# A change to a kernel

A Trainium2 kernel in raw Bass. Each change is traced through the code before it is run; then its result is given, and at the end why.

## The inputs

From the reference program:

~~~python
kernel_name = 'mk_flamingo_gated_d2_seqx_r4_6a0ac6'
~~~

The reference program's inputs, by name, type and shape:

~~~text
x: float32 [8, 512, 256]
ctx_1024: float32 [8, 512, 256]
mask_Bx1xS2_if1: int32 [8, 1, 512]
g_xattn: float32 [2]
g_ffn: float32 [2]
L0_xattn_wq: float32 [256, 256]
L0_xattn_bq: float32 [256]
L0_xattn_wk: float32 [256, 256]
L0_xattn_bk: float32 [256]
L0_xattn_wv: float32 [256, 256]
L0_xattn_bv: float32 [256]
L0_xattn_wo: float32 [256, 256]
L0_xattn_bo: float32 [256]
L0_ffn_wg: float32 [256, 8]
L0_ffn_fc1_w: float32 [8, 1024, 256]
L0_ffn_fc1_b: float32 [8, 1024]
L0_ffn_fc2_w: float32 [8, 1024, 256]
L0_ffn_fc2_b: float32 [8, 256]
L0_ffn_ln_gamma: float32 [256]
L0_ffn_ln_beta: float32 [256]
L1_xattn_q_map: float32 [256, 256]
L1_xattn_k_map: float32 [256, 256]
L1_xattn_v_map: float32 [256, 256]
L1_xattn_output_map: float32 [256, 256]
L1_ffn_weight: float32 [256, 256]
L1_ffn_bias: float32 [256]
~~~

## The kernel

This version passes the check below. Parts that the changes do not touch are left out, as marked.

~~~python
from contextlib import ExitStack
import concourse.bass as bass
# ... lines 3 to 8 stand in the diff
ALU = mybir.AluOpType
AX = mybir.AxisListType
ds = bass.ds
P = 128
B, SEQ, D = 8, 512, 256
TPB = SEQ // P
NT = B * TPB
N = B * SEQ
KD = D // P
H, DH = 16, 16
G, HG = 4, 4
E, FF = 8, 1024
KF = FF // P
CAP = 2 * int(1.25 * ((N + E - 1) // E))
ZROWS = E * CAP // (P * B)
CHUNK = 256
NCH = CAP // CHUNK
VW = DH + 1
Q_PARTS = (0, 1, 2, 0, 1, 0)
K_PARTS = (0, 0, 0, 1, 1, 2)
PARTS_ROWS = 6 * DH
MAX_ROWS = PARTS_ROWS + 3
ALL_ROWS = MAX_ROWS + 3
FP8_MAX = 448.0
class Shared:
    pass
def need(e, sem, value):
    if not isinstance(value, int) or value > 0:
        e.wait_ge(sem, value)
def rounds(e, lag, lead=0):
    def run(body):
        first, last = (lag + 2) // 2, (B - lead) // 2
# ... lines 41 to 63 left out
class Chain:
    def __init__(self, sem, per=0):
        self.sem, self.per, self.base, self.k = sem, per, 0, 0
# ... lines 67 to 70 left out
    def did(self, ins):
        ins.then_inc(self.sem, 1)
        self.k += 1
        return self.k
    def wait(self, eng, k=None):
        k = self.k if k is None else k
        need(eng, self.sem, self.i * self.per + k)
def build(nc, a, out, stop=99):
    ctx = ExitStack()
    with ctx:
        S = Shared()
        S.nc, S.a, S.out, S.w = nc, a, out, {}
        S.sem = lambda name: ctx.enter_context(nc.semaphore(name))
        S.stage_sems, S.sems_ctx = [], ExitStack()
        S.gates = S.sem("gates")
        def sb(name, shape, dt=F32):
            return ctx.enter_context(nc.sbuf_tensor(name, shape, dt))
        def dram(name, shape, dt=F32):
            return nc.dram_tensor(name, shape, dt).ap()
        ctx.enter_context(nc.allow_non_contiguous_dma(reason="small vectors, head-wise rows"))
        S.X = sb("X", [P, NT, D])
        S.BIG = sb("BIG", [P, NT, D])
        S.ident = sb("ident", [P, P])
        S.identb = sb("identb", [P, P], BF16)
        S.onesb = sb("onesb", [P, P], BF16)
        S.triu = sb("triu", [P, P], BF16)
        S.onesrow = sb("onesrow", [1, P])
        S.rank8 = sb("rank8", [P, E])
        S.half = sb("half", [P, TPB])
        S.tg = sb("tg", [P, 4])
        for w in ("wq0", "wk0", "wv0", "wo0", "wq1", "wk1", "wv1", "wo1"):
# ... lines 102 to 107 left out
        S.b1T = sb("b1T", [P, E * KF])
        S.idx = sb("idx", [P, 2, NT])
        S.gate = sb("gate", [P, 2, NT])
        S.logit = sb("logit", [P, NT, E])
        S.onehot = sb("onehot", [P, 2 * E, NT], BF16)
        S.row_put = sb("row_put", [P, 2, NT], I32)
        S.row_get = sb("row_get", [P, 2, NT], I32)
        S.amax = sb("amax", [P, B])
        S.qs = [dram(f"qs{l}", (3, D, N), BF16) for l in range(2)]
        S.ks = [dram(f"ks{l}", (3, D, N), BF16) for l in range(2)]
        S.vs = [dram(f"vs{l}", (N, H * VW)) for l in range(2)]
        S.extra = [dram(f"extra{l}", (6, N), BF16) for l in range(2)]
        S.disp = dram("disp", (E * CAP + 2 * N, D))
        S.ybuf = dram("ybuf", (E * CAP + P, D))
        stages = [setup, project, lambda S: attention(S, 0), route, place, recycle, experts, combine,
                  lambda S: attention(S, 1), merge, quantise]
        for n, stage in enumerate(stages):
# ... lines 125 to 127 left out
def scope(S, n):
    ctx = ExitStack()
    nc = S.nc
    return (ctx, lambda name, shape, dt=F32: ctx.enter_context(nc.sbuf_tensor(f"{n}_{name}", shape, dt)),
            lambda name, shape, dt=F32: ctx.enter_context(nc.psum_tensor(f"{n}_{name}", shape, dt)),
# ... lines 133 to 143 left out
    S.stage_sems, S.sems_ctx = [], ExitStack()
def setup(S):
    nc, a = S.nc, S.a
    ctx, sb, ps, sem = scope(S, "s")
    with ctx:
        raw = [sb(f"raw{j}", [P, KD, D]) for j in range(4)]
        b1raw = sb("b1raw", [E * KF, P])
# ... lines 151 to 156 left out
        pw = [ps(f"pw{j}", [P, KD, KD, P]) for j in range(4)]
        pb = ps("pb", [P, E * KF])
        ld_raw, ld, ld_mask, ld_g = sem("ld_raw"), sem("ld"), sem("ld_mask"), sem("ld_g")
        zs, id0, idd, tr, ev, vc, st = sem("zs"), sem("id0"), sem("idd"), sem("tr"), sem("ev"), sem("vc"), sem("st")
        with nc.Block() as block:
            @block.sync
            def _(e):
                for j, w in enumerate(("L0_xattn_wq", "L0_xattn_wk", "L0_xattn_wv", "L0_xattn_wo")):
# ... lines 165 to 167 left out
                e.dma_start(gl[:, 0:2], a["g_xattn"].rearrange("(o n) -> o n", o=1).broadcast_to([P, 2])).then_inc(ld_g, 16)
                e.dma_start(gl[:, 2:4], a["g_ffn"].rearrange("(o n) -> o n", o=1).broadcast_to([P, 2])).then_inc(ld_g, 16)
                n = 0
                for w, src in (("wq1", "L1_xattn_q_map"), ("wk1", "L1_xattn_k_map"),
                               ("wv1", "L1_xattn_v_map"), ("wo1", "L1_xattn_output_map"), ("wg", "L0_ffn_wg")):
                    e.dma_start(S.w[w][:, :, :], a[src].rearrange("(k p) o -> p k o", p=P)).then_inc(ld, 16)
                    n += 1
                for w, src in (("bq", "L0_xattn_bq"), ("bk", "L0_xattn_bk")):
                    e.dma_start(S.w[w][:, :], a[src].rearrange("(k p) -> p k", p=P)).then_inc(ld, 16)
                    n += 1
                for w, src in (("bv_b", "L0_xattn_bv"), ("bo_b", "L0_xattn_bo"), ("gamma_b", "L0_ffn_ln_gamma"),
                               ("beta_b", "L0_ffn_ln_beta"), ("fb_b", "L1_ffn_bias")):
                    e.dma_start(S.w[w][:, :],
                                a[src].rearrange("(o n) -> o n", o=1).broadcast_to([P, D])).then_inc(ld, 16)
                    n += 1
                need(e, vc, 9)
                for l, rows in ((0, mparts), (1, mzero)):
                    e.dma_start(S.extra[l][0:3, :].rearrange("s (b t) -> b s t", b=B), rows[:, :, :]).then_inc(st, 16)
# ... lines 186 to 189 left out
            def _(e):
                e.memset(S.ident[:, :], 0.0).then_inc(id0, 1)
# ... lines 192 to 195 left out
                e.affine_select(out=S.ident[:, :], in_=S.ident[:, :], compare_op=ALU.not_equal, fill=1.0,
# ... lines 197 to 204 left out
            def _(e):
                need(e, idd, 5)
                need(e, ld_raw, 80)
                for j in range(4):
                    for k in range(KD):
                        for t in range(KD):
                            e.transpose(pw[j][:, k, t, :], raw[j][:, t, k * P:(k + 1) * P], S.ident[:, :]).then_inc(tr, 1)
                e.transpose(pb[:, :], b1raw[:, :], S.ident[0:E * KF, 0:E * KF]).then_inc(tr, 1)
            @block.scalar
            def _(e):
                need(e, ld_g, 32)
                e.activation(S.tg[:, :], gl[:, :], ACT.Tanh).then_inc(ev, 1)
                for j, w in enumerate(("wq0", "wk0", "wv0", "wo0")):
                    need(e, tr, 4 * j + 4)
                    e.activation(S.w[w][:, :, :], pw[j][:, :, :, :], ACT.Copy).then_inc(ev, 1)
                need(e, tr, 17)
                e.activation(S.b1T[:, :], pb[:, :], ACT.Copy).then_inc(ev, 1)
            @block.vector
            def _(e):
# ... lines 224 to 234 left out
                c.did(e.tensor_copy(S.identb[:, :], S.ident[:, :]))
def split3(e, c, src, rest, p0, p1, p2):
    c.did(e.tensor_copy(p0, src))
    c.wait(e)
    c.did(e.tensor_tensor(rest, src, p0, ALU.subtract))
# ... lines 240 to 242 left out
    c.did(e.tensor_tensor(p2, rest, p1, ALU.subtract))
class Norm:
    def __init__(self, S, sb, sem, n="", sets=2):
        self.S, self.sets = S, sets
# ... lines 247 to 252 left out
    def stats(self, e, b, j, src):
        need(e, self.agg, b * TPB)
        gate(self.S, e)
        for t in range(TPB):
            e.bn_stats(self.stats6[:, t, :], src[:, t, :]).then_inc(self.stated, 1)
# ... lines 258 to 267 left out
    def apply(self, e, b, j, src, dst):
        need(e, self.agg, (b + 1) * TPB)
        need(e, self.powed, b + 1)
        for t in range(TPB):
            e.tensor_scalar(dst[:, t, :], src[:, t, :], self.mv[j][:, t, 0:1], self.rstd[j][:, t:t + 1],
                            ALU.subtract, ALU.mult).then_inc(self.normed, 1)
    def wait(self, e, b):
        need(e, self.normed, (b + 1) * TPB)
def gate(S, e):
    e.sem_inc(S.gates, 1)
def project(S):
    nc, a = S.nc, S.a
    ctx, sb, ps, sem = scope(S, "p")
    with ctx:
# ... lines 282 to 290 left out
        full = {j: sb(f"full_{j}", [P, KD, SEQ]) for j in jobs}
        rest = {j: sb(f"rest_{j}", [P, KD, SEQ]) for j in jobs}
        parts = {j: sb(f"parts_{j}", [P, 3, KD, SEQ], BF16) for j in jobs}
# ... lines 294 to 306 left out
        w = {"k0": S.w["wk0"], "k1": S.w["wk1"], "q0": S.w["wq0"], "v0": S.w["wv0"], "v1": S.w["wv1"]}
        def load(e, b):
            need(e, trc, b)
            e.dma_start(cin[:, :, :], a["ctx_1024"][ds(b, 1), :, :].rearrange("o (t p) c -> p (o t) c", p=P)).then_inc(ld_c, 16)
            need(e, mke, b)
            e.dma_start(mi[:, :], a["mask_Bx1xS2_if1"][ds(b, 1), 0, :].broadcast_to([P, SEQ])).then_inc(ld_m, 16)
            need(e, ld_x, 16 * b)
            e.dma_start(S.X[:, ds(b * TPB, TPB), :], a["x"][ds(b, 1), :, :].rearrange("o (t p) c -> p (o t) c", p=P)).then_inc(ld_x, 16)
        def store(e, b):
            for j in ("k0", "v0", "k1", "v1", "q0"):
                if j[0] == "v":
                    l = int(j[1])
                    need(e, vev[l], b + 1)
                    e.dma_start(S.vs[l][ds(b * SEQ, SEQ), :].rearrange("(t p) c -> p t c", p=P),
                                va[l][:, :, :, :].rearrange("p t h c -> p t (h c)")).then_inc(kst[j], 16)
                else:
                    need(e, stp[j], b * P2 + P2)
                    for s in range(3):
                        e.dma_start(dst[j][s, :, ds(b * SEQ, SEQ)].rearrange("(t p) c -> p t c", p=P),
                                    parts[j][:, s, :, :]).then_inc(kst[j], 16)
        with nc.Block() as block:
# ... lines 328 to 340 left out
            def _(e):
                def product(j, b, src, out):
                    for t in range(KD):
                        for k in range(KD):
                            last = e.matmul(out[:, t, :], w[j][:, k, t * P:(t + 1) * P], src[:, k, :],
                                            start=(k == 0), stop=(k == KD - 1))
                    last.then_inc(pj[j], 1)
                def values(j, b, src):
                    for t in range(TPB):
                        for k in range(KD):
                            last = e.matmul(pV[:, t, :], src[:, k, t * P:(t + 1) * P], w[j][:, k, :],
# ... lines 352 to 387 left out
            def _(e):
                e.activation(bq4[:, :], S.w["bq"][:, :], ACT.Copy, scale=0.25).then_inc(one, 1)
                need(e, one, 2)
                def take_context(b):
                    need(e, trc, b + 1)
                    need(e, pj["v1"], b)
                    e.activation(cT[:, :, :], pT[0][:, :, :], ACT.Copy).then_inc(cte, 1)
                take_context(0)
                @loop3(e, B)
                def _(b, last):
                    def casts(j):
                        need(e, stp[j], b * P2 + FULL)
                        need(e, kst[j], 48 * b)
                        e.activation(parts[j][:, 0, :, :], full[j][:, :, :], ACT.Copy).then_inc(stp[j], 1)
                        need(e, stp[j], b * P2 + REST)
                        e.activation(parts[j][:, 1, :, :], rest[j][:, :, :], ACT.Copy).then_inc(stp[j], 1)
# ... lines 404 to 406 left out
                    for t in range(KD):
                        e.activation(full["k1"][:, t, :], pJ[0][:, t, :], ACT.Copy).then_inc(stp["k1"], 1)
# ... lines 409 to 411 left out
                    e.activation(va[1][:, :, :, 0:DH], pV.rearrange("p t (h c) -> p t h c", h=H), ACT.Copy).then_inc(vev[1], 1)
# ... lines 413 to 421 left out
            def _(e):
# ... lines 423 to 438 left out
                def _(b, last):
                    def remainders(j):
                        need(e, stp[j], b * P2 + P0)
                        e.tensor_tensor(rest[j][:, :, :], full[j][:, :, :], parts[j][:, 0, :, :], ALU.subtract).then_inc(stp[j], 1)
                        need(e, stp[j], b * P2 + P1)
                        e.tensor_tensor(parts[j][:, 2, :, :], rest[j][:, :, :], parts[j][:, 1, :, :], ALU.subtract).then_inc(stp[j], 1)
# ... lines 445 to 463 left out
def attention(S, l):
    nc = S.nc
    ctx, sb, ps, sem = scope(S, f"a{l}")
# ... lines 467 to 469 left out
    with ctx:
# ... lines 471 to 489 left out
        maxed, reduced, cut, nturned, nout = (sem(x) for x in ("maxed", "reduced", "cut", "nturned", "nout"))
# ... lines 491 to 504 left out
        with nc.Block() as block:
            @block.sync
            def _(e):
                def load(b, g):
                    at = ds(b * SEQ, SEQ)
# ... lines 510 to 536 left out
            def _(e):
                e.memset(nparts[:, :], 0.0).then_inc(cut, 1)
# ... lines 539 to 542 left out
                def parts(b, g):
                    n = b * G + g
                    need(e, reduced, (n + 1) * NMAX)
                    need(e, nturned, n)
                    need(e, cut, 4 * n + 1)
                    gate(S, e)
                    e.tensor_copy(nparts[:, 0:NMAX], nmax[g][:, :]).then_inc(cut, 1)
                    need(e, cut, 4 * n + 2)
                    e.tensor_tensor(nrest[:, :], nmax[g][:, :], nparts[:, 0:NMAX], ALU.subtract).then_inc(cut, 1)
                    need(e, cut, 4 * n + 3)
                    gate(S, e)
                    e.tensor_copy(nparts[:, NMAX:2 * NMAX], nrest[:, :]).then_inc(cut, 1)
                    need(e, cut, 4 * n + 4)
                    e.tensor_tensor(nparts[:, 2 * NMAX:3 * NMAX], nrest[:, :], nparts[:, NMAX:2 * NMAX],
                                    ALU.subtract).then_inc(cut, 1)
# ... lines 558 to 570 left out
            def _(e):
# ... lines 572 to 598 left out
                def body(e, b, g, first, last):
                    n = b * G + g
                    for s in range(SLOTS):
# ... lines 602 to 606 left out
                        for h in (2 * pair, 2 * pair + 1):
                            mm = e.matmul(pscore[s % 2][:, h % 2, :], k[g][0:ALL_ROWS, h, t * P:(t + 1) * P],
                                          q[g][0:ALL_ROWS, h, :], start=True, stop=True)
                        mm.then_inc(scored, 1)
                        if not (last and g >= G - 2):
                            b2, g2 = ahead(b, g, 2)
# ... lines 613 to 640 left out
            def _(e):
                def take_outputs(n):
                    need(e, summed, (n + 1) * TPB)
                    need(e, turned, n)
                    e.activation(osb[:, :], pout[:, :], ACT.Copy).then_inc(oout, 1)
# ... lines 646 to 658 left out
            def _(e):
                e.memset(pout[:, :], 0.0).then_inc(clear, 1)
                def reduce(b, g, js):
                    n = b * G + g
                    for j in js:
                        if j == 0:
                            need(e, cut, 4 * n - 11)
# ... lines 666 to 674 left out
                def normalise(b, g):
# ... lines 676 to 680 left out
                    e.tensor_tensor(S.BIG[:, ds(b * TPB, TPB), g * HG * DH:(g + 1) * HG * DH].rearrange("p t (h c) -> p t h c", c=DH),
                                    turn[:, :, :, 0:DH],
                                    rden[:, :, :].rearrange("p t (h o) -> p t h o", o=1).broadcast_to([P, TPB, HG, DH]),
# ... lines 684 to 702 left out
def tiles(b):
    return ds(b * TPB, TPB)
def turn(e, S, out, src):
    for k in range(KD):
        for t in range(TPB):
            last = e.transpose(out[:, k, t * P:(t + 1) * P], src[:, t, k * P:(k + 1) * P], S.ident[:, :])
# ... lines 709 to 714 left out
def over_tiles(v, n=TPB):
    return v[:, :].rearrange("p (o d) -> p o d", o=1).broadcast_to([P, n, D])
def route(S):
    nc = S.nc
    ctx, sb, ps, sem = scope(S, "r")
    with ctx:
# ... lines 721 to 726 left out
        pA, pH, pY = (ps(x, [P, KD, SEQ]) for x in ("pA", "pH", "pY"))
        pYt = pY[:, :, :].rearrange("p k (t o) -> p (k t) o", o=D)
# ... lines 729 to 731 left out
        with nc.Block() as block:
            @block.tensor
            def _(e):
# ... lines 735 to 738 left out
                def output(b):
                    need(e, ate, b + 1)
                    need(e, ybd, b)
                    apply_weight(e, pYt, attT, S.w["wo0"]).then_inc(yd, 1)
                def turn_normed(b):
                    nb.wait(e, b)
                    need(e, hte, b)
                    turn(e, S, pH, hn).then_inc(trh, 1)
# ... lines 747 to 763 left out
            def _(e):
                def stage(b):
                    need(e, tra, b)
                    gate(S, e)
                    e.activation(att[:, :, :], S.BIG[:, tiles(b), :], ACT.Copy).then_inc(staged, 1)
                def take_attention(b):
                    need(e, tra, b + 1)
                    need(e, yd, b)
                    e.activation(attT[:, :, :], pA[:, :, :], ACT.Copy).then_inc(ate, 1)
                def keep(b):
# ... lines 774 to 776 left out
                    e.activation(S.BIG[:, tiles(b), :], hn[:, :, :], ACT.Copy).then_inc(kept, 1)
                def take_normed(b):
                    need(e, trh, b + 1)
                    need(e, ld, b)
                    e.activation(hT[:, :, :], pH[:, :, :], ACT.Copy).then_inc(hte, 1)
# ... lines 782 to 819 left out
def place(S):
    nc = S.nc
    ctx, sb, ps, sem = scope(S, "l")
    SET = 2
    with ctx:
# ... lines 825 to 830 left out
        rows = [sb(f"rows{j}", [P, TPB, D]) for j in range(SET)]
        at = [sb(f"at{j}", [P, 2, TPB], I32) for j in range(SET)]
# ... lines 833 to 836 left out
        mm, sp, vc, exd, chosen = sem("mm"), sem("sp"), sem("vc"), sem("exd"), sem("chosen")
# ... lines 838 to 840 left out
        with nc.Block() as block:
            @block.tensor
            def _(e):
                need(e, chosen, 1)
                flat = S.onehot[:, :, :].rearrange("p e t -> p (e t)")
                e.matmul(pC[:, :, :].rearrange("p e t -> p (e t)"), S.triu[:, :], flat, start=True, stop=True).then_inc(mm, 1)
                e.matmul(pT[:, :, :].rearrange("p e t -> p (e t)"), S.onesb[:, :], flat, start=True, stop=True).then_inc(mm, 1)
            @block.scalar
            def _(e):
# ... lines 850 to 852 left out
                def _(i):
                    for j in range(SET):
                        need(e, put[j], 16 * 2 * TPB * i)
                        gate(S, e)
                        e.activation(rows[j][:, :, :], S.BIG[:, ds((i * SET + j) * TPB, TPB), :], ACT.Copy).then_inc(copied[j], 1)
            @block.vector
            def _(e):
                c = Chain(vc)
                c.begin(0)
                each_expert = lambda v: v.rearrange("p (t o) -> p t o", o=1).broadcast_to([P, NT, E])
                c.did(e.tensor_reduce(lmax[:, :], S.logit[:, :, :], AX.X, ALU.max))
                c.wait(e)
                c.did(e.tensor_tensor(less[:, :, :], S.logit[:, :, :], each_expert(lmax[:, :]), ALU.subtract))
# ... lines 866 to 872 left out
                for kk in range(2):
# ... lines 874 to 877 left out
                    ranks = S.rank8[:, :].rearrange("p (o x) -> p o x", o=1).broadcast_to([P, NT, E])
# ... lines 879 to 884 left out
                    ins = e.tensor_copy(S.onehot[:, kk * E:(kk + 1) * E, :].rearrange("p x t -> p t x"), is_top[:, :, :])
                    if kk == 0:
                        c.did(ins)
# ... lines 888 to 890 left out
                    else:
                        ins.then_inc(chosen, 1)
# ... lines 893 to 899 left out
                c.did(e.tensor_tensor(S.gate[:, :, :], top[:, :, :],
                                      gr[:, :].rearrange("p (o t) -> p o t", o=1).broadcast_to([P, 2, NT]), ALU.mult))
                need(e, chosen, 1)
                need(e, mm, 2)
                c.did(e.tensor_copy(tot[:, :, :], pT[:, :, :]))
                c.wait(e)
                src = tot
                for n, d in enumerate((1, 2, 4, 8, 16)):
                    dst = scan[n % 2]
                    c.did(e.tensor_tensor(dst[:, :, d:NT], src[:, :, d:NT], src[:, :, 0:NT - d], ALU.add))
                    c.did(e.tensor_copy(dst[:, :, 0:d], src[:, :, 0:d]))
                    c.wait(e)
                    src = dst
                c.did(e.tensor_tensor(loc[:, :, :], src[:, :, :], tot[:, :, :], ALU.subtract))
# ... lines 914 to 916 left out
                c.did(e.tensor_tensor(mine[:, E:2 * E, :], mine[:, E:2 * E, :],
                                      src[:, 0:E, NT - 1:NT].broadcast_to([P, E, NT]), ALU.add))
# ... lines 919 to 933 left out
                c.did(e.tensor_tensor(t3[:, :, :], t2[:, :, :], keep[:, :, :], ALU.mult))
                c.wait(e)
                c.did(e.tensor_scalar(S.row_get[:, :, :], t3[:, :, :], float(E * CAP), None, ALU.add))
                need(e, sp, 1)
                c.did(e.tensor_tensor(t4[:, :, :], pos[:, :, :], spare[:, :, :], ALU.subtract))
                c.wait(e)
                c.did(e.tensor_tensor(off[:, :, :], t4[:, :, :], keep[:, :, :], ALU.mult))
                c.wait(e)
                c.did(e.tensor_tensor(S.row_put[:, :, :], off[:, :, :], spare[:, :, :], ALU.add))
                c.wait(e)
                @loop(e, B // SET)
                def _(i):
                    for j in range(SET):
                        need(e, put[j], 16 * 2 * TPB * i)
                        e.tensor_copy(at[j][:, :, :], S.row_put[:, :, ds((i * SET + j) * TPB, TPB)]).then_inc(listed[j], 1)
            @block.gpsimd
            def _(e):
                e.iota(spare[:, :, :], pattern=[[N, 2], [P, NT]], base=E * CAP, channel_multiplier=1,
                       allow_small_or_imprecise_dtypes=True).then_inc(sp, 1)
                @loop(e, B // SET)
                def _(i):
                    for j in range(SET):
                        need(e, copied[j], i + 1)
                        need(e, listed[j], i + 1)
                        gate(S, e)
                        for kk in range(2):
                            for t in range(TPB):
                                e.indirect_dma_start(S.disp[:, :], bass.IndirectOffsetOnAxis(ap=at[j][:, kk, t:t + 1], axis=0),
                                                     rows[j][:, t, :], None).then_inc(put[j], 16)
                for j in range(SET):
                    need(e, put[j], 16 * 2 * TPB * (B // SET))
# ... lines 965 to 989 stand in the diff
                def _(i):
                    body(e, i, False)
                body(e, E // 2 - 1, True)
            return run
# ... lines 994 to 1003 stand in the diff
                    for x in range(2):
                        n = i * 2 + x
                        for ch in range(NCH):
                            m, j = n * NCH + ch, (x * NCH + ch) % 2
# ... lines 1008 to 1034 stand in the diff
                    last.then_inc(trr, 1)
                def body(e, i, last):
                    for x in range(2):
                        n = i * 2 + x
# ... lines 1039 to 1068 stand in the diff
            def _(e):
                def body(e, i, last):
                    for x in range(2):
# ... lines 1072 to 1106 stand in the diff
                    e.tensor_scalar(S.w[w][:, :], S.w[w][:, :], S.tg[:, 2:3], None, ALU.mult).then_inc(scaled, 1)
                need(e, scaled, 2)
                e.tensor_tensor(S.X[:, :, :], S.X[:, :, :], over_tiles(S.w["beta_b"], NT), ALU.add).then_inc(scaled, 1)
# ... lines 1110 to 1115 stand in the diff
                def body(e, i, last):
                    for mi in range(2 * NCH):
                        m = i * 2 * NCH + mi
                        need(e, ye, m + 1)
                        e.dma_start(S.ybuf[ds(m * CHUNK, CHUNK), :].rearrange("(t p) d -> p t d", p=P), y[mi % 2][:, :, :]
                                    ).then_inc(yst[mi % 2], 16)
                pairs(body)(e)
                for j in range(2):
                    need(e, yst[j], 16 * NCH * (E // 2))
def combine(S):
    nc = S.nc
    ctx, sb, ps, sem = scope(S, "c")
    with ctx:
        at = [sb(f"at{j}", [P, 2, TPB], I32) for j in range(2)]
        yg = [sb(f"yg{j}", [P, 2, TPB, D]) for j in range(2)]
        acc = sb("acc", [P, 2, TPB, D])
        r = sb("r", [P, TPB, D])
        hn = sb("hn", [P, TPB, D])
        hT = sb("hT", [P, KD, SEQ])
        nb1, nb2 = Norm(S, sb, sem, "1", 1), Norm(S, sb, sem, "2", 1)
        full, rest = sb("full", [P, KD, SEQ]), sb("rest", [P, KD, SEQ])
        parts = sb("parts", [P, 3, KD, SEQ], BF16)
        pH, pQ = ps("pH", [P, KD, SEQ]), ps("pQ", [P, KD, SEQ])
        got = [[sem(f"got{j}{kk}", keep=True) for kk in range(2)] for j in range(2)]
        listed, added, centred, upd, trh, hte, qd, cutq, qst = (
            sem(x) for x in ("listed", "added", "centred", "upd", "trh", "hte", "qd", "cutq", "qst"))
        ADDS = 2 * TPB
        FULL, P0, REST, P1, P2 = 1, 2, 3, 4, 5
        with nc.Block() as block:
            @block.gpsimd
            def _(e):
                def list_rows(b, j, k):
# ... lines 1148 to 1150 left out
                    e.tensor_copy(at[j][:, :, :], S.row_get[:, :, tiles(b)]).then_inc(listed, 1)
# ... lines 1152 to 1155 left out
                def gather(j, first, last):
                    for kk, t in [(n // TPB, n % TPB) for n in range(first, last)]:
                        e.indirect_dma_start(yg[j][:, kk, t, :], None, S.ybuf[:, :],
                                             bass.IndirectOffsetOnAxis(ap=at[j][:, kk, t:t + 1], axis=0)).then_inc(got[j][kk], 16)
# ... lines 1160 to 1172 left out
            def _(e):
                @rounds(e, 2)
                def _(i, j, k):
                    b = i
                    if inside(b):
                        x = S.X[:, tiles(b), :]
                        need(e, centred, b * TPB)
                        for kk in range(2):
                            need(e, got[j][kk], 16 * TPB * (k + 1))
                            for t in range(TPB):
                                e.scalar_tensor_tensor(
                                    out=acc[:, kk, t, :], in0=yg[j][:, kk, t, :], scalar=S.gate[:, kk, ds(b * TPB + t, 1)],
                                    in1=acc[:, 0, t, :] if kk else S.BIG[:, ds(b * TPB + t, 1), :].rearrange("p o d -> p (o d)"),
# ... lines 1186 to 1190 left out
                        for t in range(TPB):
                            e.scalar_tensor_tensor(out=r[:, t, :], in0=acc[:, 1, t, :], scalar=nb1.mv[0][:, t, 0:1],
                                                   in1=S.w["gamma_b"][:, :], op0=ALU.subtract, op1=ALU.mult).then_inc(centred, 1)
                    if inside(i - 2):
                        need(e, cutq, (i - 2) * P2 + P1)
                        e.tensor_tensor(parts[:, 2, :, :], rest[:, :, :], parts[:, 1, :, :], ALU.subtract).then_inc(cutq, 1)
# ... lines 1197 to 1204 left out
                    if inside(i - 1):
                        need(e, cutq, (i - 1) * P2 + P0)
                        e.tensor_tensor(rest[:, :, :], full[:, :, :], parts[:, 0, :, :], ALU.subtract).then_inc(cutq, 1)
# ... lines 1208 to 1211 left out
            def _(e):
                @loop(e, B)
                def _(b):
                    nb2.wait(e, b)
                    need(e, hte, b)
                    turn(e, S, pH, hn).then_inc(trh, 1)
# ... lines 1218 to 1225 left out
            def _(e):
                @loop(e, B)
                def _(b):
                    need(e, trh, b + 1)
                    need(e, qd, b)
                    e.activation(hT[:, :, :], pH[:, :, :], ACT.Copy).then_inc(hte, 1)
                    need(e, qd, b + 1)
                    need(e, cutq, b * P2)
                    e.activation(full[:, :, :], pQ[:, :, :], ACT.Copy, scale=0.25).then_inc(cutq, 1)
                    need(e, cutq, b * P2 + FULL)
                    need(e, qst, 48 * b)
                    e.activation(parts[:, 0, :, :], full[:, :, :], ACT.Copy).then_inc(cutq, 1)
                    need(e, cutq, b * P2 + REST)
                    e.activation(parts[:, 1, :, :], rest[:, :, :], ACT.Copy).then_inc(cutq, 1)
            @block.sync
            def _(e):
                @loop(e, B)
                def _(b):
                    need(e, cutq, (b + 1) * P2)
                    for s in range(3):
                        e.dma_start(S.qs[1][s, :, ds(b * SEQ, SEQ)].rearrange("(t p) c -> p t c", p=P),
                                    parts[:, s, :, :]).then_inc(qst, 16)
                need(e, qst, 48 * B)
def merge(S):
    nc = S.nc
    ctx, sb, ps, sem = scope(S, "m")
    with ctx:
# ... lines 1253 to 1256 left out
        pY = ps("pY", [P, TPB, D])
        staged, tra, ate, yd, upd, maxed = (sem(x) for x in ("staged", "tra", "ate", "yd", "upd", "maxed"))
        with nc.Block() as block:
            @block.tensor
            def _(e):
# ... lines 1262 to 1267 left out
                def _(b, j, k):
# ... lines 1269 to 1272 left out
                    apply_weight(e, pY, attT, S.w["wo1"]).then_inc(yd, 1)
            @block.scalar
            def _(e):
                def stage(b):
                    need(e, tra, b)
                    gate(S, e)
                    e.activation(att[:, :, :], S.BIG[:, tiles(b), :], ACT.Copy).then_inc(staged, 1)
                stage(0)
                @rounds(e, 0, 1)
                def _(b, j, k):
                    need(e, tra, b + 1)
                    need(e, yd, b)
                    e.activation(attT[:, :, :], pA[:, :, :], ACT.Copy).then_inc(ate, 1)
# ... lines 1286 to 1293 left out
            def _(e):
                @rounds(e, 1)
                def _(i, j, k):
                    if inside(i):
                        x = S.X[:, tiles(i), :]
                        need(e, yd, i + 1)
                        e.scalar_tensor_tensor(out=x, in0=pY[:, :, :], scalar=S.tg[:, 1:2], in1=x, op0=ALU.mult,
# ... lines 1301 to 1303 left out
                    if inside(i - 1):
# ... lines 1305 to 1308 left out
                        e.tensor_reduce(S.amax[:, ds(b, 1)], S.BIG[:, tiles(b), :], AX.XY, ALU.max,
                                        apply_absolute_value=True).then_inc(maxed, 1)
def quantise(S):
    nc, a = S.nc, S.a
    ctx, sb, ps, sem = scope(S, "q")
    EXP_BITS = 0x7F800000
    with ctx:
# ... lines 1316 to 1329 left out
        pY = [ps(f"pY{j}", [P, TPB, D]) for j in range(2)]
        ldw, vc, red, wsc, wtr, wte = (sem(x) for x in ("ldw", "vc", "red", "wsc", "wtr", "wte"))
# ... lines 1332 to 1335 left out
        def mask_exponent(e, out, src):
            return e.tensor_scalar(out.bitcast(I32), src.bitcast(I32), EXP_BITS, None, ALU.bitwise_and)
        def make_m(e, out, src):
            return e.tensor_scalar(out, src, 2.0 ** -6, 1.5 * 2.0 ** 20, ALU.max, ALU.mult)
        with nc.Block() as block:
            @block.sync
            def _(e):
                e.dma_start(w[:, :, :], a["L1_ffn_weight"].rearrange("(t p) c -> p t c", p=P)).then_inc(ldw, 16)
                @loop(e, B // 2)
                def _(i):
                    for j in range(2):
                        need(e, fin, i * 4 + 2 * j + 2)
                        e.dma_start(S.out[ds(i * 2 + j, 1), :, :].rearrange("o (t p) d -> p (o t) d", p=P),
# ... lines 1349 to 1362 left out
            def _(e):
                need(e, vc, 6)
                e.activation(v[1][:, 0:KD, :], w[:, :, :], ACT.Copy, scale=scale[:, 1:2]).then_inc(wsc, 1)
                need(e, wtr, 1)
                e.activation(wqT[:, :, :], pW[:, :, :], ACT.Copy).then_inc(wte, 1)
                need(e, wsc, 5)
                def scaled(b, i, j):
                    need(e, sc[j], i * ROUNDED)
                    gate(S, e)
                    e.activation(v[j][:, :, :], S.BIG[:, tiles(b), :], ACT.Copy, scale=scale[:, 0:1]).then_inc(sc[j], 1)
                scaled(0, 0, 0)
                scaled(1, 0, 1)
                @rounds(e, 0, 2)
                def _(b, j, i):
                    if inside(b):
                        need(e, trv, b + 1)
                        need(e, yd, b)
                        e.activation(vqT[:, :, :], pV[:, :, :], ACT.Copy).then_inc(vte, 1)
                    if inside(b + 2):
                        scaled(b + 2, i + 1, j)
            @block.tensor
            def _(e):
# ... lines 1385 to 1389 left out
                need(e, wte, 1)
                @loop(e, B // 2)
                def _(i):
                    for j in range(2):
# ... lines 1394 to 1402 left out
                        apply_weight(e, pY[j], vqT, wqT).then_inc(yd, 1)
            @block.vector
            def _(e):
# ... lines 1406 to 1408 left out
                need(e, ldw, 16)
# ... lines 1410 to 1427 left out
                e.tensor_tensor(wq[:, :, :], t1[:, 0:KD, :], m[1][:, 0:KD, :], ALU.subtract).then_inc(wsc, 1)
# ... lines 1429 to 1433 left out
                def output(b, i, j):
# ... lines 1435 to 1437 left out
                    for t in range(TPB):
                        ins = e.scalar_tensor_tensor(out=t1[:, t, :], in0=pY[j][:, t, :], scalar=inv[:, 0:1],
                                                     in1=S.w["fb_b"][:, :], op0=ALU.mult, op1=ALU.add)
                    ins.then_inc(fin, 1)
# ... lines 1442 to 1446 left out
                def _(b, j, i):
                    if inside(b + 1):
                        exponents(i + j, 1 - j)
                    if inside(b):
# ... lines 1451 to 1454 left out
                        e.tensor_tensor(vq[j][:, :, :], big[j][:, :, :], m[j][:, :, :], ALU.subtract).then_inc(sc[j], 1)
# ... lines 1456 to 1476 left out
~~~

## The check

Each version is built for the chip and then run in the instruction-level simulator with its race detector on. The run must end, and the outputs must be finite and agree with the reference within bounds. A version can fail by a data race, a semaphore race, a deadlock, NaN or inf, wrong values, a read of memory that it has not written, or a refusal by the build. The simulator fills memory that was never written with NaN and refuses most reads of bytes that still belong to an earlier tile.

## Change 1, to the kernel above

~~~diff
--- before.py
+++ after.py
@@ -3,6 +3,7 @@
 from concourse import mybir
 F32 = mybir.dt.float32
 BF16 = mybir.dt.bfloat16
+F32R = mybir.dt.float32r
 I32 = mybir.dt.int32
 U32 = mybir.dt.uint32
 ACT = mybir.ActivationFunctionType
@@ -965,25 +966,32 @@
 def experts(S):
     nc, a = S.nc, S.a
     ctx, sb, ps, sem = scope(S, "e")
+    HI, LO = range(2)
+    PASSES = ((HI, HI), (HI, LO), (LO, HI))
     with ctx:
-        raw1 = [sb(f"raw1{x}", [P, KF, D]) for x in range(2)]
-        w1T = [sb(f"w1T{x}", [P, KD, FF]) for x in range(2)]
-        w2 = [sb(f"w2{x}", [P, KF, D]) for x in range(2)]
+        parts = lambda name, shape: [sb(f"{name}_{p}", shape, F32R) for p in ("hi", "lo")]
+        raw1 = sb("raw1", [P, KF, D])
+        w1T = [parts(f"w1T{x}", [P, KD, FF]) for x in range(2)]
+        raw2 = sb("raw2", [P, KF, D])
+        w2 = [parts(f"w2{x}", [P, KF, D]) for x in range(2)]
         b2 = [sb(f"b2{x}", [P, D]) for x in range(2)]
-        rows = [sb(f"rows{j}", [P, 2, D]) for j in range(2)]
-        rowsT = [sb(f"rowsT{j}", [P, KD, CHUNK]) for j in range(2)]
-        hid = sb("hid", [P, KF, CHUNK])
-        y = [sb(f"y{j}", [P, 2, D]) for j in range(2)]
+        rowsT = [parts(f"rowsT{j}", [P, KD, CHUNK]) for j in range(2)]
+        full = [sb(f"full{q}", [P, 2, CHUNK]) for q in range(2)]
+        hid = parts("hid", [P, KF, CHUNK])
+        rows = [S.w["wq0"], S.w["wk0"]]
+        y = [S.w["wv0"], S.w["wo0"]]
         pw = [ps(f"pw{j}", [P, 4, P]) for j in range(2)]
         pX = ps("pX", [P, KD, CHUNK])
         pH = [ps(f"pH{j}", [P, 2, CHUNK]) for j in range(KF // 2)]
         pY = ps("pY", [P, 2, D])
-        ldw = [sem(f"ldw{x}") for x in range(2)]
+        ldw1, ldw2 = sem("ldw1"), sem("ldw2")
+        ldb = [sem(f"ldb{x}") for x in range(2)]
         ldr = [sem(f"ldr{j}") for j in range(2)]
-        trw, wte, trr, rte, up, act, down, ye = (sem(x) for x in ("trw", "wte", "trr", "rte", "up", "act", "down", "ye"))
-        scaled = sem("scaled")
+        trw, wte, w2e, trr, rte, up, act, hi, lo, down, ye, scaled = (
+            sem(x) for x in ("trw", "wte", "w2e", "trr", "rte", "up", "act", "hi", "lo", "down", "ye", "scaled"))
         yst = [sem(f"yst{j}", keep=True) for j in range(2)]
         WG = 4
+        HQ = KF // 2
         def pairs(body):
             def run(e):
                 @loop(e, E // 2 - 1)
@@ -994,10 +1002,14 @@
         with nc.Block() as block:
             @block.sync
             def _(e):
-                def load_weights(n, x):
-                    e.dma_start(raw1[x][:, :, :], a["L0_ffn_fc1_w"][ds(n, 1), :, :].rearrange("o (j p) d -> p (o j) d", p=P)).then_inc(ldw[x], 16)
-                    e.dma_start(w2[x][:, :, :], a["L0_ffn_fc2_w"][ds(n, 1), :, :].rearrange("o (j p) d -> p (o j) d", p=P)).then_inc(ldw[x], 16)
-                    e.dma_start(b2[x][:, :], a["L0_ffn_fc2_b"][ds(n, 1), :].broadcast_to([P, D])).then_inc(ldw[x], 16)
+                def load_fc1(n):
+                    need(e, trw, n * WG)
+                    e.dma_start(raw1[:, :, :], a["L0_ffn_fc1_w"][ds(n, 1), :, :].rearrange("o (j p) d -> p (o j) d", p=P)).then_inc(ldw1, 16)
+                def load_fc2(n, x):
+                    need(e, w2e, n * 2 * WG)
+                    e.dma_start(raw2[:, :, :], a["L0_ffn_fc2_w"][ds(n, 1), :, :].rearrange("o (j p) d -> p (o j) d", p=P)).then_inc(ldw2, 16)
+                    need(e, ye, (n - 1) * NCH)
+                    e.dma_start(b2[x][:, :], a["L0_ffn_fc2_b"][ds(n, 1), :].broadcast_to([P, D])).then_inc(ldb[x], 16)
                 def load_rows(m, j):
                     e.dma_start(rows[j][:, :, :], S.disp[ds(m * CHUNK, CHUNK), :].rearrange("(t p) d -> p t d", p=P)).then_inc(ldr[j], 16)
                 def body(e, i, last):
@@ -1008,27 +1020,29 @@
                             if not (last and x == 1 and ch >= NCH - 2):
                                 need(e, trr, m + 1)
                                 load_rows(m + 2, j)
-                        if not last:
-                            need(e, ye, (n + 1) * NCH)
-                            load_weights(n + 2, x)
-                load_weights(0, 0)
+                            if ch == NCH - 1 and not last:
+                                load_fc1(n + 2)
+                                load_fc2(n + 2, x)
+                load_fc1(0)
                 load_rows(0, 0)
                 load_rows(1, 1)
-                load_weights(1, 1)
+                load_fc2(0, 0)
+                load_fc1(1)
+                load_fc2(1, 1)
                 pairs(body)(e)
             @block.tensor
             def _(e):
-                def turn_weights(n, x, w, loads):
+                def turn_weights(n, x, w):
                     m, k, j0 = n * WG + w, w // 2, (w % 2) * 4
                     if w == 0:
-                        need(e, ldw[x], loads * 48)
-                    need(e, wte, m - 1)
+                        need(e, ldw1, (n + 1) * 16)
+                    need(e, wte, (m - 1) * 2)
                     for j in range(4):
-                        last = e.transpose(pw[w % 2][:, j, :], raw1[x][:, j0 + j, k * P:(k + 1) * P], S.ident[:, :])
+                        last = e.transpose(pw[w % 2][:, j, :], raw1[:, j0 + j, k * P:(k + 1) * P], S.ident[:, :])
                     last.then_inc(trw, 1)
                 def turn_rows(m, j, loads):
                     need(e, ldr[j], 16 * loads)
-                    need(e, rte, m)
+                    need(e, rte, 2 * m)
                     for k in range(KD):
                         for t in range(2):
                             last = e.transpose(pX[:, k, t * P:(t + 1) * P], rows[j][:, t, k * P:(k + 1) * P], S.ident[:, :])
@@ -1039,30 +1053,35 @@
                         for ch in range(NCH):
                             mi = x * NCH + ch
                             m, j = n * NCH + ch, mi % 2
-                            need(e, rte, m + 1)
+                            need(e, rte, 2 * m + 2)
                             if ch == 0:
-                                need(e, wte, (n + 1) * WG)
-                            for q in range(KF // 2):
-                                need(e, act, m * (KF // 2) + q + 1)
+                                need(e, wte, (n + 1) * WG * 2)
+                            for q in range(HQ):
+                                need(e, act, (m - 1) * HQ + q + 1)
                                 for f in (2 * q, 2 * q + 1):
                                     for k in range(KD):
-                                        mm = e.matmul(pH[q][:, f % 2, :], w1T[x][:, k, f * P:(f + 1) * P], rowsT[j][:, k, :],
-                                                      start=(k == 0), stop=(k == KD - 1))
+                                        for n_pass, (pl, pr) in enumerate(PASSES):
+                                            mm = e.matmul(pH[q][:, f % 2, :], w1T[x][pl][:, k, f * P:(f + 1) * P],
+                                                          rowsT[j][pr][:, k, :], start=(k == 0 and n_pass == 0),
+                                                          stop=(k == KD - 1 and n_pass == 2))
                                 mm.then_inc(up, 1)
                             if not (last and mi == 2 * NCH - 1):
                                 turn_rows(m + 1, (mi + 1) % 2, i * NCH + (mi + 1) // 2 + 1)
                             if ch < WG and not (last and x == 1):
-                                turn_weights(n + 1, 1 - x, ch, i + 1 + x)
+                                turn_weights(n + 1, 1 - x, ch)
+                            if ch == 0:
+                                need(e, w2e, (n + 1) * 2 * WG)
                             need(e, ye, m)
                             for t in range(2):
                                 for f in range(KF):
                                     if t == 0 and f % 2 == 0:
-                                        need(e, act, (m + 1) * (KF // 2) + f // 2 + 1)
-                                    mm = e.matmul(pY[:, t, :], hid[:, f, t * P:(t + 1) * P], w2[x][:, f, :],
-                                                  start=(f == 0), stop=(f == KF - 1))
+                                        need(e, lo, m * HQ + f // 2 + 1)
+                                    for n_pass, (pl, pr) in enumerate(PASSES):
+                                        mm = e.matmul(pY[:, t, :], hid[pl][:, f, t * P:(t + 1) * P], w2[x][pr][:, f, :],
+                                                      start=(f == 0 and n_pass == 0), stop=(f == KF - 1 and n_pass == 2))
                             mm.then_inc(down, 1)
                 for w in range(WG):
-                    turn_weights(0, 0, w, 1)
+                    turn_weights(0, 0, w)
                 turn_rows(0, 0, 1)
                 pairs(body)(e)
             @block.scalar
@@ -1072,35 +1091,60 @@
                         n = i * 2 + x
                         for ch in range(NCH):
                             m = n * NCH + ch
-                            need(e, down, m)
-                            for q in range(KF // 2):
-                                need(e, up, m * (KF // 2) + q + 1)
+                            for q in range(HQ):
+                                hq = m * HQ + q
+                                need(e, up, hq + 1)
+                                need(e, lo, hq - 1)
                                 gate(S, e)
                                 for f in (2 * q, 2 * q + 1):
-                                    ins = e.activation(hid[:, f, :], pH[q][:, f % 2, :], ACT.Silu, bias=S.b1T[:, ds(n * KF + f, 1)])
+                                    ins = e.activation(full[q % 2][:, f % 2, :], pH[q][:, f % 2, :], ACT.Silu,
+                                                       bias=S.b1T[:, ds(n * KF + f, 1)])
                                 ins.then_inc(act, 1)
-                e.sem_inc(act, KF // 2)
+                                if q == 0:
+                                    need(e, down, m)
+                                need(e, act, hq + 1)
+                                e.activation(hid[HI][:, 2 * q:2 * q + 2, :], full[q % 2][:, :, :], ACT.Copy).then_inc(hi, 1)
                 pairs(body)(e)
             @block.vector
             def _(e):
+                def cut(hi, lo, src, count, before):
+                    e.tensor_copy(hi, src).then_inc(count, 1)
+                    need(e, count, before + 1)
+                    e.tensor_tensor(lo, src, hi, ALU.subtract).then_inc(count, 1)
                 def take_weights(n, x, w):
                     m, k, j0 = n * WG + w, w // 2, (w % 2) * 4
                     need(e, trw, m + 1)
-                    e.tensor_copy(w1T[x][:, k, j0 * P:(j0 + 4) * P], pw[w % 2][:, :, :]).then_inc(wte, 1)
+                    cut(w1T[x][HI][:, k, j0 * P:(j0 + 4) * P], w1T[x][LO][:, k, j0 * P:(j0 + 4) * P],
+                        pw[w % 2][:, :, :], wte, 2 * m)
+                def cut_fc2(n, x, w):
+                    if w == 0:
+                        need(e, ldw2, (n + 1) * 16)
+                    at = slice(2 * w, 2 * w + 2)
+                    cut(w2[x][HI][:, at, :], w2[x][LO][:, at, :], raw2[:, at, :], w2e, 2 * (n * WG + w))
                 def take_rows(m, j):
                     need(e, trr, m + 1)
-                    e.tensor_copy(rowsT[j][:, :, :], pX[:, :, :]).then_inc(rte, 1)
+                    cut(rowsT[j][HI][:, :, :], rowsT[j][LO][:, :, :], pX[:, :, :], rte, 2 * m)
                 def body(e, i, last):
                     for x in range(2):
                         n = i * 2 + x
                         for ch in range(NCH):
                             mi = x * NCH + ch
                             m, j = n * NCH + ch, mi % 2
+                            more = ch < WG and not (last and x == 1)
+                            for q in range(HQ):
+                                hq = m * HQ + q
+                                need(e, hi, hq + 1)
+                                e.tensor_tensor(hid[LO][:, 2 * q:2 * q + 2, :], full[q % 2][:, :, :],
+                                                hid[HI][:, 2 * q:2 * q + 2, :], ALU.subtract).then_inc(lo, 1)
+                                if q == 0 and more:
+                                    cut_fc2(n + 1, 1 - x, ch)
                             if not (last and mi == 2 * NCH - 1):
                                 take_rows(m + 1, (mi + 1) % 2)
-                            if ch < WG and not (last and x == 1):
+                            if more:
                                 take_weights(n + 1, 1 - x, ch)
                             need(e, down, m + 1)
+                            if ch == 0:
+                                need(e, ldb[x], (i + 1) * 16)
                             need(e, yst[j], 16 * (i * NCH + mi // 2))
                             e.tensor_tensor(y[j][:, :, :], pY[:, :, :], over_tiles(b2[x], 2), ALU.add).then_inc(ye, 1)
                 for w in ("gamma_b", "beta_b"):
@@ -1110,6 +1154,8 @@
                 for w in range(WG):
                     take_weights(0, 0, w)
                 take_rows(0, 0)
+                for w in range(WG):
+                    cut_fc2(0, 0, w)
                 pairs(body)(e)
             @block.gpsimd
             def _(e):
~~~

### Trace

1. The diff, in order.
   - `F32R` is added.
   - Buffers: `raw1` becomes single and `raw2` is new. `w1T`, `w2`, `rowsT` and `hid` become hi/lo pairs in F32R, and `full[2]` is new. `rows` and `y` become `S.w["wq0"]`, `wk0`, `wv0`, `wo0`.
   - Semaphores: `ldw1`, `ldw2`, `ldb`, `w2e`, `hi` and `lo` are new. `wte` and `rte` now count two per step.
   - Sync: `load_weights` splits into `load_fc1` and `load_fc2`.
   - Tensor: three passes per product, with changed `act`, `lo`, `w2e`, `rte` and `wte` waits.
   - Scalar: Silu goes into `full`, then a Copy goes into `hid[HI]`. `e.sem_inc(act, KF // 2)` is dropped.
   - Vector: `cut`, `cut_fc2` and the `hid[LO]` subtraction are new, along with an `ldb` wait.

2. Constants: CAP 1280, NCH 5, KF 8, HQ 4, WG 4, and E/2 = 4 pairs, of which the last is run statically.

3. Space per partition. Experts: `w1T` 32 KiB, `w2` 32, `raw1` and `raw2` 16, `hid` 16, `rowsT` 8, `full` 4, `b2` 2, so 110 KiB = 112640 bytes. Persistent: `X` and `BIG` 65536; eight weights at 2048 bytes make 16384 if they are [P, KD, D] fp32 (lines 102 to 107 are not printed); five broadcast rows 5120; the small items about 5.3 KB. That is about 92.3 KB. The total of about 205.0 KB is under the about 208 KiB that the Trainium skill's SBUF page gives as usable, with nearly 8 KB left. PSUM: `pw` 2 banks, `pX` 1, `pH` 4, `pY` 1, eight in all and unchanged.

4. Are the borrowed weights dead? `wq0`, `wk0` and `wv0` feed `project`, and `wo0` feeds `output` in `route`. Both stages precede `experts`. The printed later stages use `wq1` and `wo1`. `rows` is filled by DMA before `turn_rows` reads it, and `y` by Vector before the store. The stores are awaited by `need(e, yst[j], 16 * NCH * (E // 2))`. Closed.

5. Weight loads. `load_fc1(0)` waits for nothing. `load_fc1(1)` waits `trw` 4, meaning all four groups of expert 0 are transposed. In expert n at ch 4, `load_fc1(n + 2)` waits `trw` (n+2)*4; expert n+1 is transposed in ch 0 to 3 of expert n, so the count is reached. Tensor waits `ldw1` (n+1)*16 before its first transpose, so two loads never share the semaphore in flight.

6. `raw2` and `b2`. `load_fc2(n)` waits `w2e` 8n. Expert 0's eight come before `pairs`; expert n+1's come in ch 0 to 3 of expert n. `b2[x]` is overwritten only after `ye` (n-1)*5, when the last reader, expert n-2, is done. Vector waits `ldb[x]` (i+1)*16 at ch 0. For n = 7, the load is issued in i=2, x=1; the last pair loads nothing. These counts meet.

7. `pw` and `pX`. `need(e, wte, (m - 1) * 2)` asks for groups up to m-2, the last user of `pw[w % 2]`, at two increments each: m=2 gives 2, m=3 gives 4, and m=4 (n=1, w=0) gives 6. `need(e, rte, 2 * m)` asks for both halves of cut m-1 before `pX` is rewritten. In `cut`, `need(e, count, before + 1)` orders the subtraction after the copy. That is the wait the VectorE page calls for, since its DRAIN does not make a same-engine read-after-write safe.

8. `full` and `hid`. At hq, `need(e, lo, hq - 1)` means the subtraction hq-2, the last reader of `full[q % 2]`, has ended; its `hi` copy ended before it. `need(e, act, hq + 1)` orders Silu before Copy. `need(e, down, m)` at q = 0 frees `hid[HI]`. Vector itself waited for `down` m at the end of the previous chunk, which frees `hid[LO]`. Tensor reads after `lo` m*4+f//2+1, which implies `hi`. Closed for m = 0, 17 and 39.

9. Can the order deadlock? In chunk m Tensor does up q0..q3, row turn, weight turn, then down. Vector does lo q0, `cut_fc2`, lo q1..q3, `take_rows`, `take_weights`, then waits `down`. Scalar needs only `up`, `lo` and `down` m. `cut_fc2(1, ..)` at m = 0 needs `load_fc2(1)`, whose `w2e` 8 was produced before the bodies. The load for n+2 sits behind `ye` only for `b2`, after `raw2` is issued. No cycle.

10. Dropped `sem_inc`. Tensor's wait moves from m*4+q+1 to (m-1)*4+q+1, the same meaning without four seeded increments. If i is a loop register in the first trip, the values are -3..0, and Scalar's `hq - 1` is -1. `need` skips only nonpositive ints. Would a negative register value hang? Mathematically the waits are satisfied, and `need(e, cut, 4 * n - 11)` in attention has the same form, though its driver and `loop` are not printed. The Trainium skill does not say. This stays a residual risk.

11. PSUM groups. `start` is true only for k 0, pass 0, and `stop` at the last pass. The second half of a `pH` bank starts after the first has ended, and clearing bits leaves data, by the PSUM page. So six passes accumulate in `pH` and 24 in `pY`.

12. Operands. Both matmul sides are F32R, with every half written as F32R by Vector or Scalar. `tensor_tensor` takes one PSUM source and one SBUF source. In `take_weights` the source view is [P, 4, 128] against [P, 512]; element counts and order agree. The earlier `tensor_copy` had that mismatch, but the binary form is new. A refusal of differing views cannot be shown from these lines, so the concern remains open.

13. Values. hi*hi + hi*lo + lo*hi drops only lo*lo, which is second order in the rounding. Biases are unchanged.

14. Forecast: the buffers, counts and order close. The riskiest new access is the reuse of `full[q % 2]`, closed by `need(e, lo, hq - 1)`. The negative first-trip waits and the unequal view shapes leave real doubt, but neither is a shown fault; a pass is expected.

Verdict before the run: it passes the check (chance of passing: 62 in 100).

### Result

The version passed the check.

## Why change 1 passed

A near version failed with a semaphore race:

~~~text
SemaphoreRace: Activation (I-9099) waits for semaphore $212 e_hidden >= 2, which can be met by DVE (I-10319) (incremented it to 2) and also by Activation (I-9096) (incremented it to 3): on hardware the wait may pass after either.
~~~

From that version to this one:

~~~diff
--- before.py
+++ after.py
@@ -988,6 +988,6 @@
         ldb = [sem(f"ldb{x}") for x in range(2)]
         ldr = [sem(f"ldr{j}") for j in range(2)]
-        trw, wte, w2e, trr, rte, up, act, hidden, down, ye, scaled = (
-            sem(x) for x in ("trw", "wte", "w2e", "trr", "rte", "up", "act", "hidden", "down", "ye", "scaled"))
+        trw, wte, w2e, trr, rte, up, act, hi, lo, down, ye, scaled = (
+            sem(x) for x in ("trw", "wte", "w2e", "trr", "rte", "up", "act", "hi", "lo", "down", "ye", "scaled"))
         yst = [sem(f"yst{j}", keep=True) for j in range(2)]
         WG = 4
@@ -1076,5 +1076,5 @@
                                 for f in range(KF):
                                     if t == 0 and f % 2 == 0:
-                                        need(e, hidden, (m * HQ + f // 2 + 1) * 2)
+                                        need(e, lo, m * HQ + f // 2 + 1)
                                     for n_pass, (pl, pr) in enumerate(PASSES):
                                         mm = e.matmul(pY[:, t, :], hid[pl][:, f, t * P:(t + 1) * P], w2[x][pr][:, f, :],
@@ -1095,5 +1095,5 @@
                                 hq = m * HQ + q
                                 need(e, up, hq + 1)
-                                need(e, hidden, (hq - 1) * 2)
+                                need(e, lo, hq - 1)
                                 gate(S, e)
                                 for f in (2 * q, 2 * q + 1):
@@ -1104,5 +1104,5 @@
                                     need(e, down, m)
                                 need(e, act, hq + 1)
-                                e.activation(hid[HI][:, 2 * q:2 * q + 2, :], full[q % 2][:, :, :], ACT.Copy).then_inc(hidden, 1)
+                                e.activation(hid[HI][:, 2 * q:2 * q + 2, :], full[q % 2][:, :, :], ACT.Copy).then_inc(hi, 1)
                 pairs(body)(e)
             @block.vector
@@ -1134,7 +1134,7 @@
                             for q in range(HQ):
                                 hq = m * HQ + q
-                                need(e, hidden, 2 * hq + 1)
+                                need(e, hi, hq + 1)
                                 e.tensor_tensor(hid[LO][:, 2 * q:2 * q + 2, :], full[q % 2][:, :, :],
-                                                hid[HI][:, 2 * q:2 * q + 2, :], ALU.subtract).then_inc(hidden, 1)
+                                                hid[HI][:, 2 * q:2 * q + 2, :], ALU.subtract).then_inc(lo, 1)
                                 if q == 0 and more:
                                     cut_fc2(n + 1, 1 - x, ch)
~~~

The place most easily broken is the reuse of `full[q % 2]`. Silu for step hq overwrites the buffer that the Vector subtraction of step hq-2 reads. `need(e, lo, hq - 1)` keeps it right, because `lo` is incremented only by that subtraction. A count of hq-1 therefore means subtractions 0 to hq-2 have ended.

In the near version Activation's Copy and the Vector subtraction both incremented `hidden`. At hq = 2 the wait was `need(e, hidden, (hq - 1) * 2)`, that is 2. The message names exactly `e_hidden >= 2`, met by DVE's increment to 2 (the subtraction of step 0) or by Activation's increment, likely the Copy of step 1. Nothing orders that Copy after the subtraction: at hq = 1 the wait is for 0. Two Copies could reach 2 while the subtraction still reads `full[0]`, and Silu would then overwrite it (not run).

The split gives each count one engine: `.then_inc(hi, 1)` on Activation, `.then_inc(lo, 1)` on Vector. Tensor's `need(e, lo, m * HQ + f // 2 + 1)` still implies `hi`, since each subtraction waits `need(e, hi, hq + 1)`. The rule that a wait must not be meetable by different unordered increments comes from the check and the message.

On a chip. No chip run of this version is shown, and a pass in the simulator leaves that open.

The trace in hindsight. The forecast was right. Step 8 decided it: `lo` at hq-1 frees `full[q % 2]`, and `lo` implies `hi`. It did not say that each count has a single incrementing engine, which is what the near version lacked.

Step 9 is false in "Scalar needs only `up`, `lo` and `down` m": Scalar also waits `need(e, act, hq + 1)`, on its own Silu increment, so the absence of a cycle stands. Step 4 says that the printed later stages use `wq1` and `wo1`; only `wo1` is printed there, in `merge`, and no use of `wq1` is printed. Among the new subtractions, step 12's "`tensor_tensor` takes one PSUM source and one SBUF source" holds only for `take_weights` and `take_rows`; in `cut_fc2` and the `hid[LO]` subtraction both sources are in SBUF. None of these slips touches the verdict.

The result settles, for the checker, step 12's doubt over the [P, 4, 128] view against [P, 512] and step 3's space total; for step 10 it shows only that the first-trip waits of -3 to 0 and -1 did no harm here, not that a negative register value would pass. Steps 3, 4 and 10 rested partly on left-out lines.

To carry over. When two engines alternate on a double-buffered tile, check that each waited count is incremented by one engine only, or that the other engine's next increment is ordered after the one meant or after the wait; otherwise one engine running ahead can meet the wait.
